# A change to a kernel

A Trainium2 kernel in raw Bass. Each change is traced through the code before it is run; then its result is given, and at the end why.

## The inputs

The reference program's inputs, by name, type and shape:

~~~text
x: float32 [4, 512, 128]
ctx_768: float32 [4, 77, 96]
mask_BxS2_bf1: bool [4, 77]
L0_xattn_Wq: float32 [128, 128]
L0_xattn_bq: float32 [128]
L0_xattn_Wkv: float32 [256, 96]
L0_xattn_bkv: float32 [256]
L0_xattn_Wo: float32 [128, 128]
L0_xattn_bo: float32 [128]
L0_ffn_clip_x: float32 [1]
L0_ffn_clip_down: float32 [1]
L0_ffn_w_gate: float32 [352, 128]
L0_ffn_w_up: float32 [352, 128]
L0_ffn_w_down: float32 [128, 352]
L1_xattn_Wq: float32 [128, 128]
L1_xattn_Wk: float32 [96, 128]
L1_xattn_Wv: float32 [96, 128]
L1_xattn_Wo: float32 [128, 128]
L1_ffn_gate_w: float32 [8, 128]
L1_ffn_gate_b: float32 [8]
L1_ffn_rms_w: float32 [8]
L1_ffn_w1: float32 [8, 128, 256]
L1_ffn_b1: float32 [8, 256]
L1_ffn_w2: float32 [8, 256, 128]
L1_ffn_b2: float32 [8, 128]
~~~

## The kernel

This version passes the check below. Parts that the changes do not touch are left out, as marked.

~~~python
from contextlib import ExitStack
import numpy as np
import concourse.bass as bass
from concourse import mybir
F32 = mybir.dt.float32
F32R = mybir.dt.float32r
BF16 = mybir.dt.bfloat16
U8 = mybir.dt.uint8
ALU = mybir.AluOpType
ACT = mybir.ActivationFunctionType
AX = mybir.AxisListType
B, S, D = 4, 512, 128
NT = S // 128
M, MP = 77, 78
# ... lines 15 to 24 left out
C_VMASK, C_DMASK, C_BQ = 133, 133 + 2 * HW, 133 + 2 * HW + 16
CW = C_BQ + 2
I0 = 352
IT = [128, 128, 96]
# ... lines 29 to 38 left out
ORDER = {
# ... lines 40 to 51 left out
    "DVE": (
# ... lines 53 to 56 left out
        "hround/0 hround/1 hround/2 down/0 lnx/0 hround/3 down/1 q/0 lnx/1 lnx/2 down/2 tok/0/0-1 lnx/3 tok/0/2-7 q/1 tok/0/8-15 twice/0 tok/1/0 "
        "max/0 down/3 tok/1/1-2 q/2 tok/1/3-15 twice/1 tok/2/0-1 max/1 tok/2/2-4 q/3 tok/2/5 on/0 tok/2/6-11 wo/0 tok/2/12-15 twice/2 tok/3/0 ln/0 "
        "tok/3/1 ln/1 ln/2 max/2 tok/3/2 ln/3 tok/3/3-4 x1/0 tok/3/5-6 on/1 tok/3/7 gset/0 tok/3/8-13 wo/1 tok/3/14-15 twice/3 max/3 x1/1 on/2 wo/2 "
        "experts/0 on/3 experts/1 experts/2 experts/3 wo/3 experts/4 experts/5 experts/6 experts/7 experts/8 experts/9 experts/10 experts/11 "
        "experts/12 experts/13 experts/14 experts/15",
    ),
    "PE": (
        "spin0/0 spin0/1 xt/0 spin0/2 spin0/3 q/0 spin0/4 vr0/0 vr0/1 spin0/5 tok/0/0-1 vr0/2 tok/0/2 vr0/3 xt/1 tok/0/3 spin0/6 tok/0/4 q/1 "
        "tok/0/5-6 spin0/7 tok/0/7-15 tok/1/0 max/0 tok/1/1-2 idle/0 key/0/0 xt/2 key/0/1 tok/1/3 key/0/2 tok/1/4-5 q/2 tok/1/6 key/0/3 tok/1/7 "
        "key/0/4 tok/1/8-9 key/0/5 tok/1/10 pv/0/0 key/0/6 tok/1/11-12 key/0/7 tok/1/13 key/0/8-9 tok/1/14 key/0/10 tok/1/15 pv/0/1 key/0/11 max/1 "
        "tok/2/0 pv/0/2 tok/2/1 xt/3 idle/1 tok/2/2 key/1/0 tok/2/3 q/3 key/1/1 tok/2/4 key/1/2 tok/2/5 on/0 key/1/3 tok/2/6-7 key/1/4-5 ot/0 "
        "tok/2/8-9 key/1/6 wo/0 tok/2/10-11 key/1/7-8 tok/2/12 pv/1/0 tok/2/13 key/1/9-10 tok/2/14-15 key/1/11 tok/3/0 max/2 pv/1/1-2 tok/3/1 nt/0 "
        "idle/2 key/2/0 tok/3/2-3 key/2/1 tok/3/4 on/1 tok/3/5 key/2/2-3 tok/3/6-7 key/2/4-5 ot/1 tok/3/8-9 key/2/6 tok/3/10-11 wo/1 tok/3/12-13 "
        "key/2/7-9 pv/2/0 key/2/10 tok/3/14-15 key/2/11 pv/2/1 max/3 wqt/0 pv/2/2 idle/3 nt/1 wqt/1 wqt/2 key/3/0 on/2 key/3/1-2 kt/0 key/3/3-4 ot/2 "
        "key/3/5-6 wo/2 pv/3/0 vr/0 key/3/7 vr/1 key/3/8-9 pv/3/1 key/3/10-11 nt/2 pv/3/2 vr/2 on/3 vr/3 ot/3 wo/3 nt/3",
        "idle/0 down/0 spin1/0 idle/1 dt/0 spin1/1 down/1 spin1/2 down/2 dt/1 spin1/3 spin1/4 xt/0 dt/2 spin1/5 q/0 spin1/6 spin1/7 xt/1 tok/0/0-4 "
        "q/1 tok/0/5-8 xt/2 tok/0/9 down/3 tok/0/10-12 spin1/8 tok/0/13-15 tok/1/0-1 max/0 dt/3 q/2 spin1/9 tok/1/2 key/0/0 idle/2 tok/1/3 key/0/1 "
        "tok/1/4 key/0/2 tok/1/5 key/0/3 tok/1/6 key/0/4 tok/1/7 key/0/5-6 tok/1/8 pv/0/0 key/0/7 tok/1/9 key/0/8 tok/1/10 key/0/9 tok/1/11-12 "
        "key/0/10 tok/1/13-14 key/0/11 tok/1/15 pv/0/1 tok/2/0 max/1 tok/2/1-2 pv/0/2 tok/2/3 xt/3 q/3 tok/2/4 key/1/0 tok/2/5 key/1/1 on/0 key/1/2 "
        "tok/2/6 key/1/3-4 tok/2/7 ot/0 key/1/5 tok/2/8 key/1/6 tok/2/9 wo/0 tok/2/10 key/1/7 tok/2/11 pv/1/0-1 tok/2/12 key/1/8 tok/2/13 key/1/9 "
        "tok/2/14-15 key/1/10 tok/3/0 key/1/11 max/2 tok/3/1-2 pv/1/2 tok/3/3 x1/0 tok/3/4-6 key/2/0 on/1 key/2/1-2 tok/3/7-8 key/2/3-4 ot/1 tok/3/9 "
        "key/2/5 tok/3/10 key/2/6 tok/3/11 wo/1 tok/3/12 key/2/7 tok/3/13 key/2/8 tok/3/14 pv/2/0 key/2/9-10 tok/3/15 pv/2/1 key/2/11 max/3 experts/0 "
        "pv/2/2 x1/1 idle/3 key/3/0-1 on/2 key/3/2-5 ot/2 key/3/6-7 pv/3/0 key/3/8-9 wo/2 key/3/10-11 pv/3/1-2 experts/1 experts/2 on/3 experts/3 "
        "experts/4 ot/3 wo/3 experts/5 experts/6 experts/7 experts/8 experts/9 experts/10 experts/11 experts/12 experts/13 experts/14 experts/15",
    ),
}
def build(nc, a, out):
    with ExitStack() as ctx:
# ... lines 85 to 91 left out
        xn = sb("xn", [128, B * NT, D])
        stats = sb("stats", [128, B, NT, 6])
# ... lines 94 to 99 left out
        ident = cst[:, 0:128]
# ... lines 101 to 107 left out
        wq, wo = wqo[:, 0:2, :], wqo[:, 2:4, :]
        bq = cst[:, C_BQ:C_BQ + 2]
# ... lines 110 to 122 left out
        qhi = sb("qhi", [128, 2, S], F32R)
        qlo = sb("qlo", [128, 2, S], F32R)
# ... lines 125 to 136 left out
        xt = tbuf[:, 0:2 * S].rearrange("p (n c) -> p n c", n=2)
# ... lines 138 to 140 left out
        ot = tbuf[:, 5 * S:6 * S]
        sg = tbuf[:, 2 * S:6 * S].rearrange("p (n c) -> p n c", n=4)
        hq = tbuf[:, :].bitcast(BF16).rearrange("p (b n c) -> p b n c", b=B, n=3)
        sbuf4 = sb("sbuf4", [128, 2 * S])
        dtmp = sbuf4[:, :].rearrange("p (n c) -> p n c", n=2)
# ... lines 146 to 153 left out
        wdT = sb("wdT", [128, 3, D], BF16)
# ... lines 155 to 158 left out
        sdq = sb("sdq", [D, 1])
# ... lines 160 to 182 left out
        xh1, xl1 = qhi, qlo
# ... lines 184 to 187 left out
        tok = [ps(f"ps_tok{i}") for i in range(2)]
        key = [ps(f"ps_key{i}") for i in range(2)]
        acc = [ps(f"ps_acc{i}") for i in range(2)]
        m0 = ps("ps_m0")
        m1 = ps("ps_m1")
        gate_bank, up_bank = tok + acc, key + [m0, m1]
        x_in = [sem(f"x_in{b}") for b in range(B)]
        s_names = (
            "consts_in bo_in ctx_in wkv_in wq_in wqo_in krow_in qrow_in mask_in wffn_in clip_in w1_in w2_in gate_in "
# ... lines 197 to 203 stand in the diff
            "w1_put gelu_ready h_split w2_done yt_copied yT_put y_done out_done"
        )
        q = {n: sem(n) for n in s_names.split()}
        xn_ready = [sem(f"xn_ready{b}") for b in range(B)]
# ... lines 208 to 220 left out
        def order(engine, L):
            jobs = []
            for entry in ORDER[engine][L].split():
                job, b, *parts = entry.split("/")
                lo, _, hi = (parts[0] if parts else "0").partition("-")
                jobs += [(job, int(b), part) for part in range(int(lo), int(hi or lo) + 1)]
            return jobs
        @block.sync
        def _(sp):
# ... lines 230 to 232 left out
            sp.dma_start(wqo[:, 0, :], a["wqo"][:, 0, :]).then_inc(q["wq_in"], 16)
            x_load(1)
            sp.dma_start(wqo[:, 1:4, :], a["wqo"][:, 1:4, :]).then_inc(q["wqo_in"], 16)
# ... lines 236 to 253 left out
            for L in range(2):
# ... lines 255 to 259 left out
                for job, b, part in order("SP", L):
                    u = B * L + b
                    if job == "q":
                        s = u % 3
                        sp.wait_ge(q["q_hi"], u + 1)
                        if u >= 3:
                            sp.wait_ge(q["key_put"], 12 * (u - 2))
                        for g in range(G):
                            r = slice(32 * g, 32 * g + 32)
                            move(qst[0:32, s, g, :], qhi[r, u % 2, :], stack_q[u % 2][g])
                            if b > 0:
                                move(qst[64:96, s, g, :], qhi[r, u % 2, :], stack_q[u % 2][g])
                            if g == 0:
                                sp.wait_ge(q["q_lo"], u + 1)
                            move(qst[32:64, s, g, :], qlo[r, u % 2, :], stack_q[u % 2][g])
# ... lines 275 to 280 left out
            for b in range(B):
                sp.wait_ge(q["y_done"], b + 1)
                sp.dma_start(out[b].rearrange("(p t) d -> p t d", t=NT), xn[:, NT * b:NT * b + NT, :]).then_inc(q["out_done"], 16)
            sp.wait_ge(q["out_done"], 16 * B)
        @block.gpsimd
        def _(pool):
# ... lines 287 to 291 left out
            done(nc.gpsimd.memset(mhalf[:, :], -0.5), "pool_self")
            def rstd_of(n):
# ... lines 294 to 296 left out
                if n in LN_ON_POOL:
                    pool.wait_ge(q["rstd_ready"], n + 1)
                    for t in range(NT):
                        ins = nc.gpsimd.tensor_scalar(xn[:, NT * b + t, :], x[:, NT * b + t, :], mv[:, b, t, 0:1],
                                                      rstd[:, b, t:t + 1], ALU.subtract, ALU.mult)
                    ins.then_inc(xn_ready[b], 1)
# ... lines 303 to 327 left out
            for b in range(B):
                pool.wait_ge(xn_ready[b], 1)
                for t in range(NT):
                    done(nc.gpsimd.tensor_tensor(x[:, NT * b + t, :], x[:, NT * b + t, :], bo[:, :], ALU.add), "xb_set")
# ... lines 332 to 348 left out
            for b in range(2, B):
                v = xn[:, NT * b:NT * b + NT, :]
                pool.wait_ge(q["nt_copied"], b + 1)
                done(nc.gpsimd.tensor_scalar(v, v, rqs[:, 0:1], QMAX, ALU.mult, ALU.min), "pool_self")
                done(nc.gpsimd.tensor_scalar(v, v, -QMAX - 1.0, MAGIC, ALU.max, ALU.add), "xq_pool")
            pool.wait_ge(q["w1_in"], 16)
            done(nc.gpsimd.tensor_copy(w1h[:, :], w1f[:, :]), "pool_self")
            done(nc.gpsimd.tensor_tensor(w1l[:, :], w1f[:, :], w1h[:, :].bitcast(F32), ALU.subtract), "w1_split")
# ... lines 357 to 361 left out
            done(nc.gpsimd.tensor_copy(w2h[:, :], w1f[:, :]), "pool_self")
            done(nc.gpsimd.tensor_tensor(w2l[:, :], w1f[:, :], w2h[:, :].bitcast(F32), ALU.subtract), "w2_split")
            for n in range(3 * B, 4 * B):
                rstd_of(n)
            for b in range(B):
                pool.wait_ge(q["lg_ms"], b + 1)
                done(nc.gpsimd.tensor_scalar(s4[:, 1, :], s4[:, 0, :], 1.0 / E, EPS32, ALU.mult, ALU.add), "pool_self")
# ... lines 369 to 372 left out
        def _(act):
# ... lines 374 to 377 left out
            def weights_transposed(j):
                if j == 0:
                    act.wait_ge(q["clip_in"], 16)
                    act.activation(eclip[:, :], clip[:, :], ACT.Exp, scale=-1.0).then_inc(q["csc_ready"], 1)
                act.wait_ge(q["wqT_put"], j + 1)
                src = tok[j % 2]
                if j < 2:
                    act.activation((wgT, wuT)[j][:, :], src[:, 0:I0], ACT.Identity, bias=magic[:, 0:1]).then_inc(q["wqT_copied"], 1)
                else:
                    act.activation(wdT[:, 0:2, :], src[:, 0:256].rearrange("p (t d) -> p t d", t=2), ACT.Identity, bias=magic[:, 0:1])
                    act.activation(wdT[0:IT[2], 2, :], src[0:IT[2], 256:384], ACT.Identity, bias=magic[0:IT[2], 0:1]).then_inc(q["wqT_copied"], 1)
            def keys_widened(b0, b1):
                for half, src in enumerate((khi, klo)):
                    for hh_ in range(HG):
                        ins = act.activation(kbd[:, half, b0:b1, hh_, :], src[:, b0 * MP:b1 * MP].rearrange("p (b j) -> p b j", b=b1 - b0).bitcast(F32),
                                             ACT.Copy, scale=kmask[:, hh_:hh_ + 1])
                return ins
            def attention(L):
                for job, b, j in order("ACT", L):
                    u = B * L + b
                    if job == "key":
# ... lines 399 to 401 left out
                        act.wait_ge(q["key_put"], n + 1)
                        if u >= 1:
                            act.wait_ge(q["pv_put"], 3 * (u - 1) + j // G + 1)
# ... lines 405 to 410 stand in the diff
                        act.activation(xt[:, u % 2, :], m0[:, :], ACT.Copy).then_inc(q["xt_copied"], 1)
                    if job == "copy":
                        act.wait_ge(q["pv_put"], 3 * (u + 1))
                        if u >= 1:
                            act.wait_ge(q["on_put"], u)
# ... lines 416 to 428 stand in the diff
                                act.wait_ge(q["key_put"], 12 * (u - 2))
                            for g in range(G):
                                act.dma_start(qst[64:96, u % 3, g, :].bitcast(F32), qhi[32 * g:32 * g + 32, u % 2, :].bitcast(F32)
                                              ).then_inc(stack_q[u % 2][g], 16)
                    if job == "ot":
# ... lines 434 to 440 stand in the diff
                            act.wait_ge(q["mt_split"], u)
                        act.activation(mthi[:, :], m0[0:2 * H, :], ACT.Copy).then_inc(q["mt_hi"], 1)
                    if job == "wqt":
# ... lines 444 to 452 left out
                        keys_widened(0, B).then_inc(q["k_split"], 1)
                    if job == "nt":
                        act.wait_ge(q["nt_put"], b + 1)
# ... lines 456 to 464 stand in the diff
                    if job == "hscale":
                        if b == 1:
                            act.wait_ge(q["rq_ready"], 2)
                        act.activation(h0[:, b, :, :], h0[:, b, :, :], ACT.Identity, scale=rqs[:, 1:2], bias=magic[:, 1:2]).then_inc(q["h_scaled"], 1)
                    if job == "hround":
                        if b > 0:
                            act.wait_ge(q["hq_f"], b + 2)
                            act.activation(hq[:, b, :, :], h0[:, b, :, :], ACT.Identity, bias=magic[:, 0:1]).then_inc(q["hq_ready"], 1)
                            continue
                        for n, tt in halves(b):
                            act.wait_ge(q["hq_f"], n)
                            act.activation(hq[:, b, :, tt], h0[:, b, :, tt], ACT.Identity, bias=magic[:, 0:1]).then_inc(q["hq_ready"], 1)
# ... lines 477 to 480 left out
            def x_hi(b):
# ... lines 482 to 487 left out
                act.activation(xh1[:, b % 2, :], m0[:, :], ACT.Copy).then_inc(q["x1_hi"], 1)
            def expert_step(n):
                if n < NH * B:
# ... lines 491 to 495 left out
                    act.activation(hf[:, n % HR, :], (tok + key)[n % 4][:, :], ACT.Gelu, bias=b1[:, n % NH:n % NH + 1]).then_inc(q["gelu_ready"], 1)
                if n % NH == 8 and 2 <= n // NH + 1 < B:
                    x_hi(n // NH + 1)
                if n % NH == HLAG + 1 and n >= NH:
# ... lines 500 to 505 left out
                    act.activation(yt[:, :], acc[b % 2][:, :], ACT.Identity, bias=b2s[:, 0:1]).then_inc(q["yt_copied"], 1)
            attention(0)
            def x_integers(b):
# ... lines 509 to 512 left out
                act.activation(xqt[:, b, :], xn[:, NT * b:NT * b + NT, :].rearrange("p t d -> p (t d)"), ACT.Identity, bias=magic[:, 0:1]
# ... lines 514 to 517 left out
            for n in range(3 * B):
                b, i3 = divmod(n, 3)
                w = IT[i3]
# ... lines 521 to 523 left out
                act.activation(sg[0:w, n % 4, :], gate_bank[n % 4][0:w, :], ACT.Silu, scale=gus[0:w, i3:i3 + 1]).then_inc(q["silu_ready"], 1)
# ... lines 525 to 531 left out
        @block.vector
        def _(dve):
            link_n = [0]
            def link(ins):
# ... lines 536 to 546 stand in the diff
                nc.vector.tensor_scalar(veps[:, b, :], mv[:, b, :, 1], LN_EPS, None, ALU.add).then_inc(q["var_ready"], 1)
            def ln_apply(n):
                b = n % B
                if n in LN_ON_POOL:
                    return
                dve.wait_ge(q["rstd_ready"], n + 1)
# ... lines 553 to 558 stand in the diff
                if L == 0:
                    dve.wait_ge(q["consts_in"], 16)
                    link(nc.vector.tensor_copy(kf[:, :], key[0][:, 0:B * MP]))
                else:
                    dve.wait_ge(q["mask_in"], 32)
                    link(nc.vector.memset(cmask[:, :, M:MP], 0))
                    dve.wait_ge(q["k_split"], 1)
                    link(nc.vector.tensor_tensor(kf[:, :], tok[0][:, 0:B * MP], cmask[:, :, :].rearrange("p b j -> p (b j)"), ALU.mult))
                link(nc.vector.tensor_copy(khi[:, :], kf[:, :]))
                ins = nc.vector.tensor_tensor(klo[:, :], kf[:, :], khi[:, :].bitcast(F32), ALU.subtract)
                if L == 1:
                    ins.then_inc(q["k_parts"], 1)
                else:
                    link(ins)
# ... lines 573 to 576 left out
            def v_blocks(L, b):
# ... lines 578 to 580 left out
                bank = (acc, tok)[L][b % 2]
                src = bank[:, 0:NC * D].rearrange("p (c g x) -> p c g x", c=NC, g=G)
# ... lines 583 to 586 left out
            def extra_mask():
                dve.wait_ge(q["mask_in"], 32)
                row = kextra[96:97, :].rearrange("p (b h j) -> p b h j", b=B, h=HG)
                for hh_ in range(HG):
                    ins = nc.vector.tensor_scalar(row[:, :, hh_, 0:M], cmask[96:97, :, 0:M], -1.0, -NEG, ALU.add, ALU.mult)
                ins.then_inc(q["extra_ready"], 1)
            def weight_scales():
                dve.wait_ge(q["wffn_in"], 80)
                link(nc.vector.memset(wmx[:, :], 1.0))
# ... lines 596 to 598 left out
                link(nc.vector.tensor_reduce(wmx[:, 6:7], wd0[:, :], AX.X, ALU.max, apply_absolute_value=True))
                link(nc.vector.tensor_scalar(wmx[:, :], wmx[:, :], 1.0 / QMAX, None, ALU.mult))
                link(nc.vector.reciprocal(rwm[:, :], wmx[:, :]))
            def weights_rounded():
                for j, w in ((0, wg0), (3, wu0)):
                    for t in range(3):
                        ins = nc.vector.tensor_scalar(w[0:IT[t], t, :], w[0:IT[t], t, :], rwm[0:IT[t], j + t:j + t + 1], MAGIC, ALU.mult, ALU.add)
                ins = nc.vector.tensor_scalar(wd0[:, :], wd0[:, :], rwm[:, 6:7], MAGIC, ALU.mult, ALU.add)
                ins.then_inc(q["wq_rounded"], 1)
            def clip_scales():
                dve.wait_ge(q["csc_ready"], 1)
                link(nc.vector.tensor_scalar(eclip[:, :], eclip[:, :], 1.0, None, ALU.add))
                link(nc.vector.reciprocal(csc[:, :], eclip[:, :]))
                link(nc.vector.tensor_scalar(csc[:, :], csc[:, :], 1.0 / QMAX, None, ALU.mult))
            def attention(L):
                for job, b, j in order("DVE", L):
                    u = B * L + b
                    if job == "tok":
                        n = 16 * u + j
                        g, t = divmod(j, NT)
                        dve.wait_ge(q["tok_put"], n + 1)
                        if j == 0 and u >= 2:
                            dve.wait_ge(q["mt_put"], u - 1)
# ... lines 622 to 631 stand in the diff
                        dve.wait_ge(q["on_put"], u + 1)
                        wide = m0[:, :].rearrange("p (n x) -> p n x", x=32)
                        last = m1[:, :].rearrange("p (n x) -> p n x", x=32)
                        nc.vector.reciprocal(rden[:, :, 0:3], wide[:, :, HW:HW + 3])
                        link(nc.vector.reciprocal(rden[:, :, 3:4], last[:, :, HD:HD + 1]))
                        if u >= 1:
                            dve.wait_ge(q["ot_put"], u)
                        heads = on[:, :, :].rearrange("p t d -> p (t d)").rearrange("p (n h d) -> p n h d", h=HG, d=HD)
                        nc.vector.tensor_tensor(heads[:, :, 0:3, :], wide[:, :, 0:HW].rearrange("p n (h d) -> p n h d", h=3),
                                                rden[:, :, 0:3].unsqueeze(3).broadcast_to([128, NT * G, 3, HD]), ALU.mult)
# ... lines 642 to 647 stand in the diff
                        nc.vector.tensor_tensor(x[:, NT * b:NT * b + NT, :], m1[:, :].rearrange("p (t d) -> p t d", t=NT),
                                                x[:, NT * b:NT * b + NT, :], ALU.add).then_inc(q["x_attended"], 1)
                        dve.wait_ge(q["x_attended"], u + 1)
                        ln_stats(B * (2 * L + 1) + b)
                    if job == "ln":
                        n = B * (2 * L + 1) + b
                        ln_apply(n)
                        if L == 0:
                            dve.wait_ge(xn_ready[b], 2)
                            nc.vector.tensor_reduce(axb[:, 0, b:b + 1], xn[:, NT * b:NT * b + NT, :], AX.XY, ALU.max, apply_absolute_value=True
# ... lines 658 to 662 left out
                    if job == "max":
# ... lines 664 to 667 left out
                        nc.vector.scalar_tensor_tensor(mthl[:, u % 2, :], mthi[:, :].bitcast(F32), mpart, m0[0:2 * H, :],
                                                       ALU.mult, ALU.add).then_inc(q["mt_split"], 1)
                    if job == "lnstat":
                        dve.wait_ge(x_in[b], 16)
                        ln_stats(b)
# ... lines 673 to 680 left out
                    if job == "kt":
                        clip_scales()
                        key_split(1)
# ... lines 684 to 689 stand in the diff
                        dve.wait_ge(q["x_ffn"], b + 1)
                        ln_stats(2 * B + b)
                    if job == "lnx":
# ... lines 693 to 695 left out
                    if job == "gset":
                        dve.wait_ge(q["gate_in"], 80)
                        link(nc.vector.tensor_copy(gwh, gwf[:, :]))
                        nc.vector.tensor_tensor(gwl, gwf[:, :], gwh.bitcast(F32), ALU.subtract)
                        nc.vector.tensor_reduce(b2s[:, :], b2[:, :], AX.X, ALU.add).then_inc(q["b2_summed"], 1)
# ... lines 701 to 704 left out
            def hidden_rounded(b):
# ... lines 706 to 710 left out
                for n, tt in halves(b):
                    v = h0[:, b, :, tt]
                    link(nc.vector.tensor_scalar(v, v, rqs[:, 1:2], QMAX, ALU.mult, ALU.min))
                    nc.vector.tensor_scalar(v, v, -QMAX - 1.0, MAGIC, ALU.max, ALU.add).then_inc(q["hq_f"], 1)
            def x_lo(b):
# ... lines 716 to 721 left out
                nc.vector.tensor_tensor(xl1[:, b % 2, :], m0[:, :], xh1[:, b % 2, :].bitcast(F32), ALU.subtract).then_inc(q["x1_lo"], 1)
            def bc(ap):
                return ap.unsqueeze(2).broadcast_to([128, NT, E])
            def gate_a(b):
# ... lines 726 to 728 left out
                both = m1[:, 0:2 * NT * E].rearrange("p (t s e) -> p t s e", t=NT, s=2)
                link(nc.vector.tensor_tensor(lg[:, :, :], both[:, :, 0, :], gb[:, :].unsqueeze(1).broadcast_to([128, NT, E]), ALU.add))
                link(nc.vector.tensor_tensor(lg[:, :, :], both[:, :, 1, :], lg[:, :, :], ALU.add))
                link(nc.vector.tensor_tensor(lq[:, :, :], lg[:, :, :], lg[:, :, :], ALU.mult))
                nc.vector.tensor_reduce(s4[:, 0, :], lq[:, :, :], AX.X, ALU.add).then_inc(q["lg_ms"], 1)
            def gate_b(b):
                dve.wait_ge(q["lg_r"], b + 1)
                link(nc.vector.tensor_tensor(lg[:, :, :], lg[:, :, :], bc(s4[:, 2, :]), ALU.mult))
                link(nc.vector.tensor_tensor(lg[:, :, :], lg[:, :, :], rw[:, :].unsqueeze(1).broadcast_to([128, NT, E]), ALU.mult))
                link(nc.vector.tensor_scalar(lg[:, :, :], lg[:, :, :], 2.0, None, ALU.mult))
                link(nc.vector.tensor_reduce(s4[:, 3, :], lg[:, :, :], AX.X, ALU.max))
                nc.vector.tensor_tensor(lg[:, :, :], lg[:, :, :], bc(s4[:, 3, :]), ALU.subtract).then_inc(q["lg_d"], 1)
            def gate_c(b):
                dve.wait_ge(q["lg_e"], b + 1)
                link(nc.vector.tensor_reduce(s4[:, 4, :], lq[:, :, :], AX.X, ALU.add))
                link(nc.vector.reciprocal(s4[:, 4, :], s4[:, 4, :]))
                link(nc.vector.tensor_scalar(s4[:, 3, :], s4[:, 4, :], 1e-6, None, ALU.add))
                link(nc.vector.reciprocal(s4[:, 3, :], s4[:, 3, :]))
                link(nc.vector.tensor_tensor(ng[:, b % 2, :], s4[:, 4, :], s4[:, 3, :], ALU.mult))
            def expert_step(n):
                if n < NH * B:
# ... lines 750 to 754 left out
                    nc.vector.tensor_tensor(hl[:, n % HR, :], hf[:, n % HR, :], hh[:, n % HR, :].bitcast(F32), ALU.subtract).then_inc(q["h_split"], 1)
# ... lines 756 to 770 left out
                if n % NH == AT_Y and b >= 1:
                    v = b - 1
                    dve.wait_ge(q["yT_put"], v + 1)
                    for t in range(NT):
                        ins = nc.vector.scalar_tensor_tensor(xn[:, NT * v + t, :], m1[:, 128 * t:128 * t + 128],
                                                             ng[:, v % 2, t:t + 1], x[:, NT * v + t, :], ALU.mult, ALU.add)
                    ins.then_inc(q["y_done"], 1)
            def whole_max(j):
                dve.wait_ge(q["const_set"], 5)
                dve.wait_ge(q["ax_ready"], B)
                link(nc.vector.tensor_reduce(axm[:, j:j + 1], axb[:, j, :], AX.X, ALU.max))
                nc.vector.tensor_scalar(diag[:, :], ident[:, :], axm[:, j:j + 1], None, ALU.mult).then_inc(q["part_max"], 1)
                dve.wait_ge(q["bc_put"], j + 1)
                link(nc.vector.tensor_reduce(gm1[:, j:j + 1], m1[:, 0:128], AX.X, ALU.max))
                link(nc.vector.tensor_scalar(qs[:, j:j + 1], gm1[:, j:j + 1], csc[:, j:j + 1], None, ALU.mult))
# ... lines 786 to 790 left out
            def x_rounded(b):
                v = xn[:, NT * b:NT * b + NT, :]
                dve.wait_ge(q["nt_copied"], b + 1)
                link(nc.vector.tensor_scalar(v, v, rqs[:, 0:1], QMAX, ALU.mult, ALU.min))
                nc.vector.tensor_scalar(v, v, -QMAX - 1.0, MAGIC, ALU.max, ALU.add).then_inc(q["xq_ready"], 1)
# ... lines 796 to 801 left out
            for n in range(3 * B):
                b, i3 = divmod(n, 3)
                w = IT[i3]
                dve.wait_ge(q["silu_ready"], n + 1)
                dve.wait_ge(q["u_put"], n + 1)
                nc.vector.scalar_tensor_tensor(h0[0:w, b, i3, :], up_bank[n % 4][0:w, :], gus[0:w, 3 + i3:4 + i3],
                                               sg[0:w, n % 4, :], ALU.mult, ALU.mult).then_inc(q["h_ready"], 1)
                if i3 == 2:
                    dve.wait_ge(q["h_ready"], n + 1)
                    link(nc.vector.tensor_reduce(axb[:, 1, b:b + 1], h0[:, b, :, :], AX.XY, ALU.max, apply_absolute_value=True))
            whole_max(1)
            nc.vector.tensor_scalar(sdq[:, :], wmx[:, 6:7], qs[:, 1:2], None, ALU.mult).then_inc(q["sd_ready"], 1)
# ... lines 814 to 817 left out
        def _(pe):
            mm = nc.tensor.matmul
            def array_kept_busy(n, bank):
                for _ in range(n):
                    mm(bank[:, :], spin[:, 0:128], spin[:, :], start=True, stop=True)
            def keys(L):
# ... lines 824 to 827 left out
                mm((key[0], tok[0])[L][:, 0:B * MP], wk[:, L, :], ctxt[:, :, 0:MP], start=True, stop=True).then_inc(q["kt_put"], 1)
            def values(L, b):
# ... lines 830 to 838 left out
                bank = (acc, tok)[L][b % 2]
                for c in range(NC):
                    lo = MP // 2 if c == 1 else 0
                    ins = mm(bank[0:ROWS[c], D * c:D * c + D], ctxt[:, b, lo:lo + ROWS[c]], wv[:, L, :], start=True, stop=True)
                ins.then_inc(q["vr_put"], 1)
            def weights_transposed(j):
# ... lines 845 to 849 left out
                if j < 2:
                    w = (wg0, wu0)[j]
                    for t in range(3):
                        ins = nc.tensor.transpose(tok[j][:, 128 * t:128 * t + IT[t]], w[0:IT[t], t, :], ident[0:IT[t], 0:IT[t]])
                    ins.then_inc(q["wqT_put"], 1)
                if j == 2:
                    for t in range(3):
                        ins = nc.tensor.transpose(tok[0][0:IT[t], 128 * t:128 * t + 128], wd0[:, 128 * t:128 * t + IT[t]], ident[:, :])
                    ins.then_inc(q["wqT_put"], 1)
            def down(b):
                if b >= 2:
                    pe.wait_ge(q["x_ffn"], b - 1)
                for n, tt in halves(b):
                    pe.wait_ge(q["hq_ready"], n)
# ... lines 864 to 879 stand in the diff
                    if job == "tok":
                        s, n = u % 3, 16 * u + j
                        g, t = divmod(j, NT)
                        if t == 0:
                            pe.wait_ge(stack_q[u % 2][g], STQ * (u // 2 + 1))
# ... lines 885 to 892 left out
                        mm(tok[n % 2][:, 0:KG], qst[0:MASKROW + 1, s, g, 128 * t:128 * t + 128], kst[0:MASKROW + 1, b, g, :],
                           start=True, stop=True).then_inc(q["tok_put"], 1)
                    if job == "key":
# ... lines 896 to 900 left out
                            pe.wait_ge(q["p_ready"], n - 1)
                        mm(key[n % 2][0:ROWS[c], :], kst[0:KROWS, b, g, PR * c:PR * c + ROWS[c]], qst[0:KROWS, u % 3, g, :],
                           start=True, stop=True).then_inc(q["key_put"], 1)
# ... lines 904 to 913 stand in the diff
                    if job == "on":
                        pe.wait_ge(q["o_copied"], u + 1)
                        m0_free()
                        for t in range(NT):
                            nc.tensor.transpose(m0[:, 128 * t:128 * t + 128], ov[:, 128 * t:128 * t + 128], ident[:, :])
                        m1_free()
                        for t in range(NT):
                            ins = nc.tensor.transpose(m1[:, 128 * t:128 * t + 128], od[:, 128 * t:128 * t + 128], ident[:, :])
                        ins.then_inc(q["on_put"], 1)
                        n_on[0] += 1
                    if job == "ot":
                        m0_free()
                        for t in range(NT):
                            ins = nc.tensor.transpose(m0[:, 128 * t:128 * t + 128], on[:, t, :], ident[:, :])
# ... lines 928 to 937 stand in the diff
                    if job == "max":
                        pe.wait_ge(q["mx_doubled"], u + 1)
                        m0_free()
                        for t in range(NT):
                            both = mx[:, u % 2, t].rearrange("p g s h -> p (g s h)")
                            ins = nc.tensor.transpose(m0[0:2 * H, 128 * t:128 * t + 128], both, ident[:, :])
# ... lines 944 to 956 left out
                        values(0, b)
                    if job == "vr":
                        values(1, b)
# ... lines 960 to 967 stand in the diff
                        pe.wait_ge(xn_ready[b], 2)
                        m0_free()
                        for t in range(NT):
                            ins = nc.tensor.transpose(m0[:, 128 * t:128 * t + 128], xn[:, NT * b + t, :], ident[:, :])
                        ins.then_inc(q["nt_put"], 1)
# ... lines 973 to 977 left out
            def x_transposed(b):
                pe.wait_ge(xn_ready[b], 4)
                m0_free()
                for t in range(NT):
                    ins = nc.tensor.transpose(m0[:, 128 * t:128 * t + 128], xn[:, NT * b + t, :], ident[:, :])
                ins.then_inc(q["xt1_put"], 1)
                n_x1[0] += 1
            def logits(b):
                pe.wait_ge(q["x1_lo"], b + 1)
                pe.wait_ge(q["b2_summed"], 1)
                m1_free()
                for t in range(NT):
                    tt = slice(128 * t, 128 * t + 128)
                    for j, xs in enumerate((xh1, xl1)):
                        ins = mm(m1[:, 2 * E * t:2 * E * t + 2 * E], xs[:, b % 2, tt], gwhl[:, :, :].rearrange("p s e -> p (s e)"),
# ... lines 993 to 995 left out
            def expert_step(n):
                b, j = divmod(n, NH)
                if n < NH * B:
                    w = slice(128 * j, 128 * j + 128)
                    bank = (tok + key)[n % 4]
# ... lines 1001 to 1009 left out
                    mm(bank[:, :], w1l[:, w], xh1[:, b % 2, :], start=True, stop=False)
                    mm(bank[:, :], w1h[:, w], xl1[:, b % 2, :], start=False, stop=False)
                    mm(bank[:, :], w1h[:, w], xh1[:, b % 2, :], start=False, stop=True).then_inc(q["w1_put"], 1)
                m = n - HLAG
                if 0 <= m < NH * B:
# ... lines 1015 to 1022 left out
                    mm(acc[bm % 2][:, :], w2l[:, w], hh[:, m % HR, :], start=(jm == 0), stop=False)
                    mm(acc[bm % 2][:, :], w2h[:, w], hl[:, m % HR, :], start=False, stop=False)
                    mm(acc[bm % 2][:, :], w2h[:, w], hh[:, m % HR, :], start=False, stop=(jm == NH - 1)).then_inc(q["w2_done"], 1)
                if j == 8 and 2 <= b + 1 < B:
                    x_transposed(b + 1)
                if j == AT_YT and b >= 1:
                    pe.wait_ge(q["yt_copied"], b)
                    m1_free()
                    for t in range(NT):
                        ins = nc.tensor.transpose(m1[:, 128 * t:128 * t + 128], yt[:, 128 * t:128 * t + 128], ident[:, :])
# ... lines 1033 to 1038 left out
            def probs_v(L, b, c):
# ... lines 1040 to 1045 left out
                if c == 0 and u == B:
                    pe.wait_ge(q["x_ffn"], B)
                for g in range(G):
                    ins = mm(acc[c // 2][32 * g:32 * g + 32, :], vbd[0:ROWS[c], u, c, g, :], p[0:ROWS[c], G * c + g, :], start=(c != 1), stop=(c != 0))
                ins.then_inc(q["pv_put"], 1)
            n_on, n_ot, n_xt, n_mt, n_wo, n_q, n_nt, n_x1, n_lg, n_y = ([0] for _ in range(10))
            def m0_free():
                for count, name in ((n_on, "o_normed"), (n_ot, "ot_copied"), (n_xt, "xt_copied"), (n_mt, "mt_split"),
# ... lines 1054 to 1056 left out
            def m1_free():
                for count, name in ((n_on, "o_normed"), (n_wo, "x_attended"), (n_q, "q_lo"), (n_lg, "lg_ms"), (n_y, "y_done")):
                    if count[0]:
                        pe.wait_ge(q[name], count[0])
            def whole_max(j):
                pe.wait_ge(q["part_max"], j + 1)
                mm(m1[:, 0:128], ones[:, :], diag[:, :], start=True, stop=True).then_inc(q["bc_put"], 1)
# ... lines 1064 to 1068 left out
            for n in range(3 * B):
                b, i3 = divmod(n, 3)
                w, lo = IT[i3], 128 * i3
# ... lines 1072 to 1074 left out
                mm(gate_bank[n % 4][0:w, :], wgT[:, lo:lo + w], xqt[:, b, :], start=True, stop=True).then_inc(q["g_put"], 1)
# ... lines 1076 to 1079 left out
                mm(up_bank[n % 4][0:w, :], wuT[:, lo:lo + w], xqt[:, b, :], start=True, stop=True).then_inc(q["u_put"], 1)
# ... lines 1081 to 1140 left out
~~~

## The check

Each version is built for the chip and then run in the instruction-level simulator with its race detector on. The run must end, and the outputs must be finite and agree with the reference within bounds. A version can fail by a data race, a semaphore race, a deadlock, NaN or inf, wrong values, a read of memory that it has not written, or a refusal by the build. The simulator fills memory that was never written with NaN and refuses most reads of bytes that still belong to an earlier tile.

## Change 1, to the kernel above

~~~diff
--- before.py
+++ after.py
@@ -197,7 +197,7 @@
             "const_set spin_set extra_ready v_cleared kt_put k_first k_parts k_split vr_put v_set xb_set "
             "var_ready rstd_ready xt_put xt_copied q_put q_hi q_lo "
             "tok_put tok_maxed mt_put mx_doubled mt_hi mt_split key_put p_ready pv_put o_copied on_put o_normed ot_put ot_copied "
-            "att_put x_attended dve_self pool_self "
+            "d_half ds_half dT_half xf_half ot_half att_half xa_half xn_half xt_half xc_half q_half qh_half att_put x_attended dve_self pool_self "
             "wq_rounded wqT_put wqT_copied sd_ready csc_ready "
             "part_max bc_put nt_put nt_copied ax_ready h_cleared gus_ready xq_ready xq_pool rq_ready xqt_copied g_put u_put silu_ready h_ready "
             "h_scaled hq_f hq_ready d_put d_scaled dT_put x_ffn w1_split w2_split b2_summed xt1_put x1_hi x1_lo lg_put lg_ms lg_r lg_d lg_e "
@@ -405,6 +405,14 @@
                         w = ROWS[j // G]
                         act.activation(p[0:w, j, :], key[n % 2][0:w, :], ACT.Exp, scale=SCALE).then_inc(q["p_ready"], 1)
                     if job == "xt":
+                        if b == 0:
+                            if u >= 2:
+                                act.wait_ge(q["q_put"], u - 1)
+                            act.wait_ge(q["xt_half"], L + 1)
+                            act.activation(xt[:, 0, 0:256], m0[:, 0:256], ACT.Copy).then_inc(q["xc_half"], 1)
+                            act.wait_ge(q["xt_put"], u + 1)
+                            act.activation(xt[:, 0, 256:512], m0[:, 256:512], ACT.Copy).then_inc(q["xt_copied"], 1)
+                            continue
                         act.wait_ge(q["xt_put"], u + 1)
                         if u >= 2:
                             act.wait_ge(q["q_put"], u - 1)
@@ -416,13 +424,19 @@
                         act.activation(ov[:, :], acc[0][:, :], ACT.Copy)
                         act.activation(od[:, :], acc[1][:, :], ACT.Copy).then_inc(q["o_copied"], 1)
                     if job == "q":
-                        act.wait_ge(q["q_put"], u + 1)
                         if u >= 2:
                             for g in range(G):
                                 act.wait_ge(stack_q[u % 2][g], STQ * (u // 2))
                         if u == 0:
                             act.wait_ge(q["consts_in"], 16)
-                        act.activation(qhi[:, u % 2, :], m1[:, :], ACT.Identity, bias=bq[:, L:L + 1]).then_inc(q["q_hi"], 1)
+                        if b == 0:
+                            act.wait_ge(q["q_half"], L + 1)
+                            act.activation(qhi[:, 0, 0:256], m1[:, 0:256], ACT.Identity, bias=bq[:, L:L + 1]).then_inc(q["qh_half"], 1)
+                            act.wait_ge(q["q_put"], u + 1)
+                            act.activation(qhi[:, 0, 256:512], m1[:, 256:512], ACT.Identity, bias=bq[:, L:L + 1]).then_inc(q["q_hi"], 1)
+                        else:
+                            act.wait_ge(q["q_put"], u + 1)
+                            act.activation(qhi[:, u % 2, :], m1[:, :], ACT.Identity, bias=bq[:, L:L + 1]).then_inc(q["q_hi"], 1)
                         if b == 0:
                             act.wait_ge(q["q_hi"], u + 1)
                             if u >= 3:
@@ -434,7 +448,11 @@
                         act.wait_ge(q["ot_put"], u + 1)
                         if u >= 1:
                             act.wait_ge(q["att_put"], u)
-                        act.activation(ot[:, :], m0[:, :], ACT.Copy).then_inc(q["ot_copied"], 1)
+                        if u == B - 1:
+                            act.activation(ot[:, 0:256], m0[:, 0:256], ACT.Copy).then_inc(q["ot_half"], 1)
+                            act.activation(ot[:, 256:512], m0[:, 256:512], ACT.Copy).then_inc(q["ot_copied"], 1)
+                        else:
+                            act.activation(ot[:, :], m0[:, :], ACT.Copy).then_inc(q["ot_copied"], 1)
                     if job == "max":
                         act.wait_ge(q["mt_put"], u + 1)
                         if u >= 1:
@@ -456,9 +474,14 @@
                         act.wait_ge(q["ax_ready"], b + 1)
                         act.activation(xn[:, NT * b:NT * b + NT, :].rearrange("p t d -> p (t d)"), m0[:, :], ACT.Copy).then_inc(q["nt_copied"], 1)
                     if job == "down":
-                        act.wait_ge(q["d_put"], b + 1)
                         if b == 0:
                             act.wait_ge(q["sd_ready"], 1)
+                            act.wait_ge(q["d_half"], 1)
+                            act.activation(dtmp[:, 0, 0:256], acc[0][:, 0:256], ACT.Copy, scale=sdq[:, 0:1]).then_inc(q["ds_half"], 1)
+                            act.wait_ge(q["d_put"], 1)
+                            act.activation(dtmp[:, 0, 256:512], acc[0][:, 256:512], ACT.Copy, scale=sdq[:, 0:1]).then_inc(q["d_scaled"], 1)
+                            continue
+                        act.wait_ge(q["d_put"], b + 1)
                         if b >= 2:
                             act.wait_ge(q["dT_put"], b - 1)
                         act.activation(dtmp[:, b % 2, :], acc[b % 2][:, :], ACT.Copy, scale=sdq[:, 0:1]).then_inc(q["d_scaled"], 1)
@@ -536,11 +559,13 @@
                 link_n[0] += 1
                 ins.then_inc(q["dve_self"], 1)
                 dve.wait_ge(q["dve_self"], link_n[0])
-            def ln_stats(n):
+            def ln_stats_of(b, tiles):
+                for t in tiles:
+                    ins = nc.vector.bn_stats(stats[:, b, t, :], x[:, NT * b + t, :])
+                return ins
+            def ln_stats(n, tiles=range(NT)):
                 b = n % B
-                for t in range(NT):
-                    ins = nc.vector.bn_stats(stats[:, b, t, :], x[:, NT * b + t, :])
-                link(ins)
+                link(ln_stats_of(b, tiles))
                 for t in range(NT):
                     ins = nc.vector.bn_aggr(mv[:, b, t, :], stats[:, b, t, :])
                 link(ins)
@@ -553,6 +578,8 @@
                 for t in range(NT):
                     ins = nc.vector.tensor_scalar(xn[:, NT * b + t, :], x[:, NT * b + t, :], mv[:, b, t, 0:1],
                                                   rstd[:, b, t:t + 1], ALU.subtract, ALU.mult)
+                    if n in (0, 2 * B) and t == 1:
+                        ins.then_inc(q["xn_half"], 1)
                 ins.then_inc(xn_ready[b], 1)
             def key_split(L):
                 dve.wait_ge(q["kt_put"], L + 1)
@@ -622,10 +649,19 @@
                         nc.vector.tensor_reduce(mx[:, u % 2, t, g, 0, :],
                                                 tok[n % 2][:, 0:KG].rearrange("p (h j) -> p h j", h=HG), AX.X, ALU.max).then_inc(q["tok_maxed"], 1)
                     if job == "q":
-                        dve.wait_ge(q["q_hi"], u + 1)
+                        if b > 0:
+                            dve.wait_ge(q["q_hi"], u + 1)
                         if u >= 2:
                             for g in range(G):
                                 dve.wait_ge(stack_q[u % 2][g], STQ * (u // 2))
+                        if b == 0:
+                            dve.wait_ge(q["qh_half"], L + 1)
+                            nc.vector.scalar_tensor_tensor(qlo[:, 0, 0:256], m1[:, 0:256], bq[:, L:L + 1], qhi[:, 0, 0:256].bitcast(F32),
+                                                           ALU.add, ALU.subtract)
+                            dve.wait_ge(q["q_hi"], u + 1)
+                            nc.vector.scalar_tensor_tensor(qlo[:, 0, 256:512], m1[:, 256:512], bq[:, L:L + 1], qhi[:, 0, 256:512].bitcast(F32),
+                                                           ALU.add, ALU.subtract).then_inc(q["q_lo"], 1)
+                            continue
                         nc.vector.scalar_tensor_tensor(qlo[:, u % 2, :], m1[:, :], bq[:, L:L + 1], qhi[:, u % 2, :].bitcast(F32),
                                                        ALU.add, ALU.subtract).then_inc(q["q_lo"], 1)
                     if job == "on":
@@ -642,6 +678,19 @@
                         nc.vector.tensor_tensor(heads[:, :, 3, :], last[:, :, 0:HD],
                                                 rden[:, :, 3:4].broadcast_to([128, NT * G, HD]), ALU.mult).then_inc(q["o_normed"], 1)
                     if job == "wo":
+                        if u == B - 1:
+                            dve.wait_ge(q["xb_set"], NT * B)
+                            dve.wait_ge(q["att_half"], 1)
+                            lo = x[:, NT * b:NT * b + 2, :]
+                            nc.vector.tensor_tensor(lo, m1[:, 0:256].rearrange("p (t d) -> p t d", t=2), lo, ALU.add).then_inc(q["xa_half"], 1)
+                            dve.wait_ge(q["xa_half"], 1)
+                            ln_stats_of(b, range(2))
+                            dve.wait_ge(q["att_put"], u + 1)
+                            hi = x[:, NT * b + 2:NT * b + NT, :]
+                            nc.vector.tensor_tensor(hi, m1[:, 256:512].rearrange("p (t d) -> p t d", t=2), hi, ALU.add).then_inc(q["x_attended"], 1)
+                            dve.wait_ge(q["x_attended"], u + 1)
+                            ln_stats(B + b, range(2, NT))
+                            continue
                         dve.wait_ge(q["att_put"], u + 1)
                         if L == 0:
                             dve.wait_ge(q["xb_set"], NT * (b + 1))
@@ -684,6 +733,16 @@
                     if job == "vr":
                         v_blocks(1, b)
                     if job == "down":
+                        if b == 0:
+                            dve.wait_ge(q["dT_half"], 1)
+                            nc.vector.tensor_tensor(x[:, 0:2, :], acc[0][:, 0:256].rearrange("p (t d) -> p t d", t=2), x[:, 0:2, :], ALU.add).then_inc(q["xf_half"], 1)
+                            dve.wait_ge(q["xf_half"], 1)
+                            ln_stats_of(0, range(2))
+                            dve.wait_ge(q["dT_put"], 1)
+                            nc.vector.tensor_tensor(x[:, 2:4, :], acc[0][:, 256:512].rearrange("p (t d) -> p t d", t=2), x[:, 2:4, :], ALU.add).then_inc(q["x_ffn"], 1)
+                            dve.wait_ge(q["x_ffn"], 1)
+                            ln_stats(2 * B, range(2, NT))
+                            continue
                         dve.wait_ge(q["dT_put"], b + 1)
                         v = x[:, NT * b:NT * b + NT, :]
                         nc.vector.tensor_tensor(v, acc[b % 2][:, :].rearrange("p (t d) -> p t d", t=NT), v, ALU.add).then_inc(q["x_ffn"], 1)
@@ -864,16 +923,25 @@
                     for i3 in range(3):
                         w = IT[i3]
                         ins = mm(acc[b % 2][:, tt], wdT[0:w, i3, :], hq[0:w, b, i3, tt], start=(i3 == 0), stop=(i3 == 2))
-                ins.then_inc(q["d_put"], 1)
+                    if b == 0 and n == 1:
+                        ins.then_inc(q["d_half"], 1)
+                    else:
+                        ins.then_inc(q["d_put"], 1)
             def attention(L):
                 for job, b, j in order("PE", L):
                     u = B * L + b
                     if job == "xt":
-                        pe.wait_ge(xn_ready[b], 2 * L + 1)
+                        if b == 0:
+                            pe.wait_ge(q["xn_half"], L + 1)
+                        else:
+                            pe.wait_ge(xn_ready[b], 2 * L + 1)
                         m0_free()
                         if u == 0:
                             pe.wait_ge(q["consts_in"], 16)
                         for t in range(NT):
+                            if b == 0 and t == 2:
+                                ins.then_inc(q["xt_half"], 1)
+                                pe.wait_ge(xn_ready[b], 2 * L + 1)
                             ins = nc.tensor.transpose(m0[:, 128 * t:128 * t + 128], xn[:, NT * b + t, :], ident[:, :])
                         ins.then_inc(q["xt_put"], 1)
                         n_xt[0] += 1
@@ -904,10 +972,19 @@
                     if job == "pv":
                         probs_v(L, b, j)
                     if job == "q":
+                        if b == 0:
+                            pe.wait_ge(q["xc_half"], L + 1)
+                            pe.wait_ge(q["wq_in"], 16)
+                            if u == B:
+                                pe.wait_ge(q["wqo_in"], 16)
+                            m1_free()
+                            mm(m1[:, 0:256], wq[:, L, :], xt[:, 0, 0:256], start=True, stop=True).then_inc(q["q_half"], 1)
+                            pe.wait_ge(q["xt_copied"], u + 1)
+                            mm(m1[:, 256:512], wq[:, L, :], xt[:, 0, 256:512], start=True, stop=True).then_inc(q["q_put"], 1)
+                            n_q[0] += 1
+                            continue
                         pe.wait_ge(q["xt_copied"], u + 1)
                         pe.wait_ge(q["wq_in"], 16)
-                        if u == B:
-                            pe.wait_ge(q["wqo_in"], 16)
                         m1_free()
                         mm(m1[:, :], wq[:, L, :], xt[:, u % 2, :], start=True, stop=True).then_inc(q["q_put"], 1)
                         n_q[0] += 1
@@ -928,10 +1005,16 @@
                         ins.then_inc(q["ot_put"], 1)
                         n_ot[0] += 1
                     if job == "wo":
-                        pe.wait_ge(q["ot_copied"], u + 1)
+                        if u == B - 1:
+                            pe.wait_ge(q["ot_half"], 1)
+                        else:
+                            pe.wait_ge(q["ot_copied"], u + 1)
                         pe.wait_ge(q["wqo_in"], 16)
                         m1_free()
                         for t in range(NT):
+                            if u == B - 1 and t == 2:
+                                ins.then_inc(q["att_half"], 1)
+                                pe.wait_ge(q["ot_copied"], u + 1)
                             ins = mm(m1[:, 128 * t:128 * t + 128], ot[:, 128 * t:128 * t + 128], wo[:, L, :], start=True, stop=True)
                         ins.then_inc(q["att_put"], 1)
                         n_wo[0] += 1
@@ -960,8 +1043,14 @@
                     if job == "down":
                         down(b)
                     if job == "dt":
-                        pe.wait_ge(q["d_scaled"], b + 1)
+                        if b == 0:
+                            pe.wait_ge(q["ds_half"], 1)
+                        else:
+                            pe.wait_ge(q["d_scaled"], b + 1)
                         for t in range(NT):
+                            if b == 0 and t == 2:
+                                ins.then_inc(q["dT_half"], 1)
+                                pe.wait_ge(q["d_scaled"], 1)
                             ins = nc.tensor.transpose(acc[b % 2][:, 128 * t:128 * t + 128], dtmp[:, b % 2, 128 * t:128 * t + 128], ident[:, :])
                         ins.then_inc(q["dT_put"], 1)
                     if job == "nt":
~~~

### Trace

1. Hunks in order.
 - Names: twelve new semaphores ending in `_half`.
 - ACT xt, b == 0: two reads of bank m0, columns 0:256 and 256:512, into `xt[:, 0, ...]`.
 - ACT q: two reads of m1 into `qhi`, with q_half, qh_half and q_hi.
 - ACT ot, u == 3: two reads of m0, with ot_half and ot_copied.
 - ACT down, b == 0: two reads of acc[0] into `dtmp[:, 0, ...]`, with ds_half and d_scaled.
 - DVE: ln_stats takes a tile list, and ln_apply increments xn_half at t == 1 for n = 0 and 8.
 - DVE q, wo and down: halved reads of m1, m1 and acc[0].
 - PE down, xt, q, wo and dt: halved writes of acc[0], m0, m1, m1 and acc[0]. The wqo_in wait moves into the b == 0 branch of q.

2. xn_half counts. The line `if n in (0, 2 * B) and t == 1:` gives one increment for n = 0 and one for n = 8. PE waits `q["xn_half"], L + 1`, that is 1 and then 2. If n = 0 or 8 were in LN_ON_POOL, ln_apply would return early and PE would hang; that list is left out. Nothing printed says so, and the hang stays unsupported.

3. Counts of xt, b == 0. PE transposes t = 0 and 1, puts xt_half on t = 1, waits xn_ready[0] >= 1 (L = 0) or 3 (L = 1), transposes t = 2 and 3 and increments xt_put. ACT waits xt_half >= L + 1, copies, increments xc_half, then waits xt_put >= u + 1. For u = 4 the slot guard is q_put >= 3, and q_put 3 is the matmul of u = 2, the last reader of slot 0. The values agree and no wait can be filled by another increment.

4. Can PE and ACT touch m0 together there? After `ins.then_inc(q["xt_half"], 1)`, PE's only wait is `pe.wait_ge(xn_ready[b], 2 * L + 1)`. ACT meanwhile reads `m0[:, 0:256]`, gated by xt_half alone. No semaphore from ACT stands before transpose t = 2. The columns differ, but 512 fp32 columns are one 2 KiB bank, and both accesses cover all 128 partitions. The Trainium skill (PSUM) states that two different engines on one bank and quadrant at once raise PSUM_COLLISION, disjoint columns included. The pair is unordered: xn_ready comes from DVE's t = 3 instruction, about two DVE tensor_scalars after the one that allowed t = 1, and an ACT read of 256 elements takes some 400 ns. Overlap is plausible here, and this is a finding.

5. q, b == 0. PE writes `m1[:, 0:256]` with q_half, waits xt_copied, then writes `m1[:, 256:512]`. ACT's first qhi read waits only q_half. On ACT's own queue the second xt copy, which gives xt_copied, comes before the q job if its order follows the job chain; that order table is left out. After xt_copied, PE's second matmul and ACT's first qhi read of m1 have nothing between them. Next, DVE waits qh_half and reads `m1[:, 0:256]`, while ACT waits only q_put and reads `m1[:, 256:512]`. ACT read against DVE read in one bank also collides by that page. These are a second and a third unordered pair.

6. q values otherwise. qlo's first half carries no increment, but the second half's q_lo follows it on strict-FIFO DVE. The first qlo half reads `qhi[:, 0, 0:256]`, written before qh_half. The moved wqo_in wait matters only for u == 4, where b == 0, so nothing is lost for wq[:, 1].

7. ot and wo, u == 3. ACT copies ot in two parts; PE waits ot_half >= 1, runs t = 0 and 1 with att_half on t = 1, then waits ot_copied >= 4 and runs t = 2 and 3 into m1. DVE reads `m1[:, 0:256]` after att_half. PE's t = 2 waits only for ACT, not xa_half, so another PE write against a DVE read in m1 is unordered. The data sides hold: xb_set >= 16 equals the earlier NT * (b + 1) for b = 3, and n = B + b = 7 matches the former `B * (2 * L + 1) + b`.

8. Split statistics. `ln_stats_of(b, range(2))` is not linked, but the later two bn_stats on the same FIFO engine are linked before bn_aggr, as only the last of four was before. The x tiles it reads are guarded by xa_half or xf_half. That suspicion goes away.

9. down, b == 0, PE side. From `hq_f, b + 2` for b > 0 and n for b == 0, halves(0) evidently gives n = 1 and 2 and the other b one entry each, though its definition is left out. Then d_half gets 1, and d_put gets one per b. The second half's three matmuls wait only hq_ready >= 2 and write `acc[0][:, 256:512]`, while ACT may already read `acc[0][:, 0:256]` after d_half. The start=True of that group clears bits of the whole bank, but the first group has ended, so values survive.

10. dt, b == 0. ACT finishes the first half and increments ds_half, then at once, if d_put is 1, reads `acc[0][:, 256:512]`. PE, released by the same ds_half >= 1, transposes t = 0 and 1 into `acc[0][:, 0:256]`. PE's order is `down/0 spin1/0 idle/1 dt/0`. Is there a wait on d_scaled before t = 0? For b == 0 that wait stands only at t == 2. So ds_half releases the PE write into the bank that ACT's second read uses, without an order between them. The values are intact, since the columns written were already read, but the bank is shared.

11. Later in dt, t = 2 waits d_scaled, while DVE reads `acc[0][:, 0:256]` after dT_half and nothing orders it with t = 2. This is one more pair of the same kind.

12. Deadlock by the new chains: each half wait is met by an earlier job of the same chain, PE's second halves wait on DVE or ACT work that needs only PE's first half, and m0_free and m1_free still count xt_copied, q_lo and x_attended once per job. No cycle shows in the printed lines. The operands are legal: fp32 slices at multiples of 256 columns, and one PSUM input for each DVE instruction.

13. Weighing. The counts and data flow hold, so wrong values, NaN or a hang are unlikely. The halving lets one engine write or read a PSUM bank while another reads its other half, in m0, m1 and acc[0], with no semaphore between. It is first met at xt/0 of layer 0 or the q/0 that follows, and is strongest at dt/0, where the ACT copy that releases PE's write is followed on ACT by the second read. The forecast is a PSUM bank conflict reported as a data race; the remaining doubt is whether the unordered accesses overlap in the simulated timing.

Verdict before the run: it fails with a data race (chance of passing: 23 in 100).

### Result

The version failed with a data race.

~~~text
PsumBankConflict: PSUM bank conflict (core 0): Activation READ(ps_m0) and the earlier PE WRITE(ps_m0) both use PSUM bank 6, partitions 0-31, and nothing orders them: the earlier instruction is PE instruction #29 and engine Activation is only synchronized with PE instructions through #27.
Prior Instruction I-2648 :  PE Matmult out=[dt.float32@ps_m0_set+384:[[512, 128], [1, 128]]] in=[dt.float32@cst_set:[[199, 128], [1, 128]], dt.float32@xn_set+384:[[2048, 128], [1, 128]]] start_tensor_calc=True stop_tensor_calc=True is_transpose=True tile_size=(128, 128) tile_position=(0, 0)  update:S[xt_put]++1
Current Instruction I-501 : ACT Activation wait:S[xt_half]>=1 out=[dt.float32@tbuf_set:[[3072, 128], [1, 256]]] in=[dt.float32@ps_m0_set:[[512, 128], [1, 256]], 0, 1, 0] func=ActivationFunctionType.Copy  update:S[xc_half]++1
~~~

## Trying a fix

Step 4: PE #29 is transpose t = 3, at column 384 of `ps_m0`; Activation knows PE only through #27, t = 1, the `xt_half` increment. A repair needs an order for this pair and those of steps 5, 7, 9, 10 and 11.

~~~diff
--- before.py
+++ after.py
@@ -431,5 +431,5 @@
                             act.wait_ge(q["consts_in"], 16)
                         if b == 0:
-                            act.wait_ge(q["q_half"], L + 1)
+                            act.wait_ge(q["q_put"], u + 1)
                             act.activation(qhi[:, 0, 0:256], m1[:, 0:256], ACT.Identity, bias=bq[:, L:L + 1]).then_inc(q["qh_half"], 1)
                             act.wait_ge(q["q_put"], u + 1)
@@ -656,5 +656,5 @@
                                 dve.wait_ge(stack_q[u % 2][g], STQ * (u // 2))
                         if b == 0:
-                            dve.wait_ge(q["qh_half"], L + 1)
+                            dve.wait_ge(q["q_hi"], u + 1)
                             nc.vector.scalar_tensor_tensor(qlo[:, 0, 0:256], m1[:, 0:256], bq[:, L:L + 1], qhi[:, 0, 0:256].bitcast(F32),
                                                            ALU.add, ALU.subtract)
@@ -921,4 +921,6 @@
                 for n, tt in halves(b):
                     pe.wait_ge(q["hq_ready"], n)
+                    if b == 0 and n == 2:
+                        pe.wait_ge(q["ds_half"], 1)
                     for i3 in range(3):
                         w = IT[i3]
@@ -942,4 +944,5 @@
                             if b == 0 and t == 2:
                                 ins.then_inc(q["xt_half"], 1)
+                                pe.wait_ge(q["xc_half"], L + 1)
                                 pe.wait_ge(xn_ready[b], 2 * L + 1)
                             ins = nc.tensor.transpose(m0[:, 128 * t:128 * t + 128], xn[:, NT * b + t, :], ident[:, :])
@@ -1015,4 +1018,5 @@
                             if u == B - 1 and t == 2:
                                 ins.then_inc(q["att_half"], 1)
+                                pe.wait_ge(q["xa_half"], 1)
                                 pe.wait_ge(q["ot_copied"], u + 1)
                             ins = mm(m1[:, 128 * t:128 * t + 128], ot[:, 128 * t:128 * t + 128], wo[:, L, :], start=True, stop=True)
@@ -1044,12 +1048,9 @@
                         down(b)
                     if job == "dt":
-                        if b == 0:
-                            pe.wait_ge(q["ds_half"], 1)
-                        else:
-                            pe.wait_ge(q["d_scaled"], b + 1)
+                        pe.wait_ge(q["d_scaled"], b + 1)
                         for t in range(NT):
                             if b == 0 and t == 2:
                                 ins.then_inc(q["dT_half"], 1)
-                                pe.wait_ge(q["d_scaled"], 1)
+                                pe.wait_ge(q["xf_half"], 1)
                             ins = nc.tensor.transpose(acc[b % 2][:, 128 * t:128 * t + 128], dtmp[:, b % 2, 128 * t:128 * t + 128], ident[:, :])
                         ins.then_inc(q["dT_put"], 1)
~~~

PE now writes a second half only after the first half's reader has finished, in xt, wo, down and dt; in q, ACT reads after `q_put` and DVE after `q_hi`. dt starts after `d_scaled`. The counts stay as they were. The new risk is a cycle through the left-out ACT order and DVE's layer 0 order, since PE now waits inside its jobs; the printed chains show none. A hidden fault elsewhere remains possible. Chance of passing: 83 in 100.

The patched version passed the check.

The patched version was not run on a chip. The patch cures the fault by order within each bank. It gives up the overlap of PE's second halves with the first reads, in q that of the ACT and DVE reads too, and in dt that of PE's first two transposes with ACT's second read. `q_half` and `qh_half` keep increments that nothing waits for and could go. No hunk was tested alone; `n == 2` rests on the left-out `halves`.

## Why change 1 failed

The deciding rule is the Trainium skill's PSUM page: two engines must not use one bank × quadrant at once, whichever columns each takes. Before the change one `xt_put` after all four transposes released one ACT copy, and `m0_free()` held back later writes to `m0`.

A chip would be harmed whenever the two overlap: that page gives status 1004 and mostly wrong read data. No run here shows whether the two overlap.

The trace in hindsight. The forecast was right and rests on the real cause. Step 4 decided it, naming the engines, the bank, the ACT read and the rule; it names transpose t = 2 where the message names t = 3, and the same missing order covers both.

Step 12 is false in "needs only PE's first half": q's second matmul waits `xt_copied`, which needs `xt_put`, after all four transposes of xt; likewise `d_scaled` needs `d_put`. Its conclusion of no cycle stands.

Step 13's doubt, "whether the unordered accesses overlap", is settled: the message asks only for an order.

Step 9's n = 1 and 2 for `halves(0)` rested on left-out lines; the pass with `n == 2` agrees with it. Step 5 leaned on the left-out ACT order too. Step 2's doubt is gone: the patched version ran to its end, so both `xn_half` waits were met.

The further pairs of steps 5, 7, 9, 10 and 11 are real by the printed waits, but no message shows them; the patched version orders each of them.

To carry over. When a job on one PSUM bank is split by columns into halves with a semaphore each, check that every two accesses by different engines to the same quadrant of that bank are ordered, whichever halves they take; disjoint columns of one bank do not separate engines.
